# A change to a kernel

A Trainium2 kernel in raw Bass. Each change is traced through the code before it is run; then its result is given, and at the end why.

## The kernel

This version passes the check below. Parts that the changes do not touch are left out, as marked.

~~~python
from contextlib import ExitStack
import numpy as np
import concourse.bass as bass
from concourse import mybir
ALU=mybir.AluOpType; ACT=mybir.ActivationFunctionType; AX=mybir.AxisListType
F32=mybir.dt.float32; I32=mybir.dt.int32; U32=mybir.dt.uint32; BF16=mybir.dt.bfloat16
P=128; D=64; M=16384; NT=M//P; EPS=1e-5
HALVES=[(0,slice(0,D)),(1,slice(D,P))]
GI=16
AI=32
T=256; C=64; NC=T//C; LANES=2; ITERS=64//2//LANES
DECAY=-0.6065306597126334
PE_STEPS="xg proj glin zz ss vtok gtk BKt At bon G1 G2 L p2 x2 p4 x4 p8 x8 EE MKV E2 Z0 Z1 W W1T Sp0 O0 U1 Sp1 O1 U2 Sp2 O2 U3 O3 h0 yT wo".split()
ACT_STEPS="xs th za sgt tw ta t1 sq e1 e3 lnk rn V gts BKs Ats bons p2s p4s p8s EEs MKVs E2s Z0s W1Ts S1 S2 S3 Os osq lnv rstd h0s yTs".split()
# ... lines 15 to 21 stand in the diff
CW=64; NCH=RC//CW; NB=3; FPC=2
OOB=float(1<<20)
BIG=1e30
ROW=24
KBIAS=0x20000000
LOC=11; XL=7
NV=2*NT; CA=960; NCA=CA//CW; PA=P*CA; CB=RC-CA
PARTS=((0,64),(64,128))
NORMS=(((0,32),(32,64)),((64,96),(96,128)))
# ... lines 31 to 37 left out
        self.ps=banks; self.pe=pe; self.act=act; self.dve=dve; self.first=first
# ... lines 39 to 49 left out
def sort_plan():
    net=[kind for kind,d,up in network()]+["move"]
    at=0; ready=0.0
    def take(now,most):
        nonlocal at,ready
        n=m=0
        while n<most and at<len(net) and now>=ready:
            now+=2.4; n+=1
            if net[at]=="move": ready=now+20.0; m+=1
            at+=1
        return n,m
# ... lines 61 to 68 left out
def prog(nc, x, embT_d, w1T_d, tb1_d, w2T_d, rows_d, proj_d, wv_d, ag_d, lora_d, bg_d, wo_d, cols_d,
         gam_d, wr_d, br_d, w1_d, b1_d, w2_d, b2_d, qkv_d, proj1_d, wg_d, att_d, lw1_d, lb1_d, lw2_d, lb2_d, fin_d, edges, out):
    with ExitStack() as ctx:
        sb=lambda n,s,d=F32: ctx.enter_context(nc.sbuf_tensor(n,s,d))
        pt=lambda n,s,d=F32: ctx.enter_context(nc.psum_tensor(n,s,d))
        sem=lambda n: ctx.enter_context(nc.semaphore(n))
# ... lines 75 to 78 left out
        H=sb("h_res",[P,NT,D]); ident=sb("ident",[P,P]); ones_f=sb("ones_f",[P,P])
        A0=0; C0=12164; D0=31620; TOTAL=42300; S0=TOTAL-2*RC
        arena=sb("arena",[P,TOTAL])
        def bump(off,end):
            at=[off]
            def take(shape,dt=F32):
                n=int(np.prod(shape)); n=n if dt!=BF16 else (n+1)//2
                v=arena[:,at[0]:at[0]+n]; at[0]+=n
                assert at[0]<=end,(at[0],end)
                if dt!=F32: v=v.bitcast(dt)
                if len(shape)==2: v=v.rearrange("p (a b) -> p a b",b=shape[1])
                if len(shape)==3: v=v.rearrange("p (a b c) -> p a b c",b=shape[1],c=shape[2])
                return v
            take.at=at
            return take
        PS=[pt(f"bank{k}",[P,512]) for k in range(8)]
# ... lines 95 to 115 left out
        s_ld=sem("edges_loaded"); s_const=sem("constants_ready"); s_v=sem("dve_step"); s_key=sem("keys_ready")
        s_sd=sem("sort_block_ready"); s_st=sem("sort_block_stored"); s_sl=sem("sort_block_loaded")
        s_ks=sem("keys_and_pivots_stored"); s_fr=sem("row_edges_loaded"); s_sp=sem("row_steps_ready"); s_sm=sem("row_steps_multiplied"); s_sq=sem("pivots_counted"); s_i2=sem("search_indices_ready"); s_ln=[sem(f"search_rows_gathered_{b}") for b in range(2)]; s_lu=sem("search_rows_used"); s_kr=sem("keys_rearranged"); s_gx=sem("edge_sources_ready")
        s_eps=sem("end_positions_ready"); s_ep=sem("end_positions_stored"); s_epl=sem("start_positions_loaded"); s_zf=sem("zeros_for_terms_ready"); s_zs=sem("terms_zeroed")
        s_gi=sem("scatter_positions_ready"); s_ri=sem("row_indices_ready"); s_ads=sem("dst_terms_scattered"); s_adl=sem("dst_terms_loaded"); s_d0=sem("first_dst_gathered")
        s_gat=[sem(f"gathered_{k}") for k in range(NB)]; s_sum=sem("sums_ready"); s_sst=[sem(f"sums_stored_{k}") for k in range(NB)]
        s_ga=[sem(f"early_gathered_{b}") for b in range(2)]; s_spl=[sem(f"early_spilled_{b}") for b in range(2)]
        s_al=[sem(f"early_loaded_{b}") for b in range(2)]; s_ast=[sem(f"early_sums_stored_{b}") for b in range(2)]; s_am=sem("attn1_constants_set")
        s_xa=sem("exp_arguments_ready"); s_xd=sem("exp_done"); s_ct=sem("carry_ready"); s_cp=sem("carry_transposed"); s_ca=sem("carry_exp_arguments"); s_ce=sem("carry_exp_done")
        s_fg=sem("first_ends_gathered"); s_fw2=sem("first_ends_ready"); s_fs=sem("first_ends_scattered"); s_eg=[sem(f"ends_gathered_{g}") for g in range(NT//32)]
        s_na=sem("node_exp_arguments"); s_ne=sem("node_exp_done")
        TA=PARTS[0][1]
        def spans(*ivs):
            ivs=[list(iv) for iv in ivs]
            def take(shape,dt=F32):
                n=int(np.prod(shape))
                for iv in ivs:
                    if iv[0]+n<=iv[1]:
                        iv[0]+=n
                        return bump(iv[0]-n,iv[0])(shape,dt)
                assert False,(shape,ivs)
# ... lines 137 to 139 left out
        first=bump(AX0,AX0+2*CW*ROW)
# ... lines 141 to 152 left out
        s_tv=sem("table_variance")
# ... lines 154 to 157 left out
        L=[]
        for l in range(LANES):
            B=Lane(PS[4*l:4*l+4],sem(f"pe_step_{l}"),sem(f"act_step_{l}"),sem(f"dve_step_{l}"),1); L.append(B)
            B.ld=sem(f"tokens_loaded_{l}"); B.tk=tks[l]
# ... lines 162 to 171 left out
        s_w=sem("weights_loaded"); s_c=sem("masks_ready");
        s_t=sem("table_matmul"); s_ta=sem("table_act"); s_tt=sem("table_ready"); s_out=sem("out_stored"); s_z=sem("zeros_ready"); s_g=sem("pool_chain")
        col=lambda n: cols[:,COLS.index(n):COLS.index(n)+1]
        STEPS=dict(pe=PE_STEPS,act=ACT_STEPS,dve=DVE_STEPS)
        def mk(eng,me):
            def wait(l,i,*names):
                for e,st,sm in (("pe",PE_STEPS,L[l].pe),("act",ACT_STEPS,L[l].act),("dve",DVE_STEPS,L[l].dve)):
                    at=[st.index(nm.split(":")[1]) for nm in names if nm.split(":")[0]==e]
                    if at: eng.wait_ge(sm,i*len(st)+max(at)+(2 if e=="dve" else 1))
            return wait
        halves=HALVES
        s_mc=sem("layer_masks_and_node_iota_ready")
        con=bump(W0,W2)
# ... lines 185 to 193 stand in the diff
        lst=sb("ln_stat",[P,4,NT])
        s_la=sem("norm_to_act"); s_lb=sem("norm_from_act"); s_lc=sem("norm_log")
        def lanes(pref,n,banks,first=0):
            return [Lane(PS[l*banks:(l+1)*banks],sem(f"{pref}_pe_{l}"),sem(f"{pref}_act_{l}"),sem(f"{pref}_dve_{l}"),first) for l in range(n)]
        big=bump(A0,A0+3072); xTp=[rows_at(A0+3072,(t1-t0)//2,P) for t0,t1 in PARTS]
        take=bump(C0+8192,AX0)
        GC=40; lgs=take([GC,8]); t8=take([GC,8]); q0=take([GC,8]); q1=take([GC,8]); lg2=take([GC,8])
        m1=take([GC]); m2=take([GC]); i1=take([GC]); dd0=take([GC]); w12=take([2,GC]); iom=take([8])
        wfa=take([NT+4,8]); gT=take([5,512])
        FL=[]
        for l in range(2):
            B=Lane(PS[4*l:4*l+4],None,None,None,0); FL.append(B)
            B.hT=big([2,512]); B.acc=take([2,512]); B.tm=(take,big)[l]([2,512])
            B.G=bump(C0+4096*l,C0+4096*l+4096)([2,4,512])
            B.h,B.y,B.bk=(sem(f"ffn0_{n}_{l}") for n in ("hidden","expert_out","turned_back"))
            B.ge,B.mu,B.ad,B.ha=(sem(f"ffn0_{n}_{l}") for n in ("gelu","gated","added","result_added"))
            B.gl=[sem(f"ffn0_gates_loaded_{l}{b}") for b in range(2)]
        s_xn=sem("ffn0_norm_half"); s_xt=sem("ffn0_turned"); s_xs=sem("ffn0_turned_copied"); s_lg=sem("ffn0_logits"); s_gd=sem("ffn0_gate_difference"); s_gt=sem("ffn0_gate_tanh")
        s_gw=sem("ffn0_gates"); s_wt=sem("ffn0_gates_turned"); s_ws=sem("ffn0_gates_copied"); s_gst=[sem(f"ffn0_gates_stored_{c}") for c in range(2)]; NK=NT//8
        AL=lanes("attn1",4,2,first=1); take=bump(C0+8192,AX0)
# ... lines 214 to 222 stand in the diff
            B.xT=take([512]); B.hT=take([2,512]); B.ys=take([2,512])
        s_xst=[sem("xT_stored_0"),sem("xT_stored_1")]; s_tst=[sem("table_stored_0"),sem("table_stored_1")]
        s_xld=[sem("xT_loaded_0"),sem("xT_loaded_1")]; s_yst=[[sem(f"y{q}_stored_{l}") for l in range(2)] for q in range(2)]
        s_fw=sem("layer0_weights_loaded"); s_w2=sem("layer1_weights_loaded")
        def need(eng,B,steps,i,*names,gate=False):
            for e,sm in (("pe",B.pe),("act",B.act),("dve",B.dve)):
                at=[steps[e].index(nm.split(":")[1]) for nm in names if nm.split(":")[0]==e]
                if at: eng.wait_ge(sm,i*len(steps[e])+max(at)+1+(B.first if e=="dve" else 0))
        def ended(eng,L,steps,iters):
            for B in L:
                for e,sm in (("pe",B.pe),("act",B.act),("dve",B.dve)):
                    eng.wait_ge(sm,iters*len(steps[e])+(B.first if e=="dve" else 0))
# ... lines 235 to 246 left out
        s_th=sem("gate_difference_ready"); s_tw=sem("gate_tanh_ready"); s_yl=[sem("y_loaded_0"),sem("y_loaded_1")]; s_yu=sem("y_used"); s_fn=sem("tokens_ready"); s_fv=sem("final_variance"); s_fl=sem("final_log"); s_fr2=sem("final_rstd")
        s_fin=sem("final_rows_loaded")
# ... lines 249 to 253 left out
        x4=xTd.rearrange("(n p) t -> p n t",p=D); y4=yd.rearrange("(n p) (q f) -> p n q f",p=P,q=2)
        @block.sync
        def _(sp):
# ... lines 257 to 265 left out
            sp.dma_start(ad_e.rearrange("(p a b) f -> p a (b f)",p=P,a=16),zfill.unsqueeze(1).broadcast_to((P,16,512))).then_inc(s_zs,16)
            sp.dma_start(tbl.rearrange("(p a b) f -> p a (b f)",p=P,a=8),zfill[:,0:384].unsqueeze(1).broadcast_to((P,8,384))).then_inc(s_zs,16)
            moved=[0]
            def sort_moves(count):
                for _ in range(count):
                    moved[0]+=1; n=moved[0]
                    sp.wait_ge(s_sd,n)
                    if n<=2*XL:
                        k=merge_at((n+1)//2,(n+1)%2)
                        sp.dma_start(sort2,K[k]).then_inc(s_st,16)
                        sp.wait_ge(s_st,16*n)
                        sp.dma_start(K[1-k].rearrange("p (q l) -> p q l",l=16),sortx).then_inc(s_sl,16)
            sort_moves(sum(m for row in REC_AT for _,m in row))
            for l in range(LANES):
                sp.wait_ge(L[l].ld,16*(ITA+1))
                sp.wait_ge(L[l].dve,ITA*len(DVE_STEPS)+1); sp.wait_ge(L[l].pe,ITA*len(PE_STEPS)); sp.wait_ge(L[l].act,ITA*len(ACT_STEPS))
            for dst,src in [(fgam,gam_d),(fwr,wr_d),(fbr,br_d),(fw1,w1_d),(fb1,b1_d),(fw2,w2_d)]:
                sp.dma_start(dst,src).then_inc(s_fw,16)
            with nc.allow_non_contiguous_dma(reason="one bias per partition"):
# ... lines 285 to 291 stand in the diff
            for part,(t0,t1) in enumerate(PARTS):
                k0,k1=t0//8,t1//8; b0,b1=k0//2,k1//2
                if part==0: sort_moves(sum(m for _,m in PRE_AT))
                sp.wait_ge(s_ws,b1)
                for j in range(4): sp.dma_start(gd[j,:,b0:b1,:],gT[32*j:32*j+8,0:b1-b0,:]).then_inc(s_gst[part],16)
                sp.wait_ge(s_xt,k1); sp.wait_ge(s_gst[part],64)
                for k in range(k0,k1):
                    for l,B in enumerate(FL):
                        if k>=2: sp.wait_ge(B.mu,4*(k-1))
                        for h,s in HALVES:
                            sp.dma_start(B.G[s,k%2,:,:],gd[(k%2)*2+l].rearrange("(q a) b t -> a q b t",a=2)[h^l,:,k//2,:].unsqueeze(0).broadcast_to((D,4,512))).then_inc(B.gl[k%2],16)
                    if part==0 and k: sort_moves(sum(m for _,m in FFN_AT[k-1]))
                if part==0:
                    sort_moves(2*XL+1-moved[0])
                    sp.dma_start(keys2,K[0]).then_inc(s_ks,16)
                    sp.dma_start(pvp[1:P,:],pv[0:P-1,:]).then_inc(s_ks,16)
                    sp.dma_start(ep_d[0:1].unsqueeze(0),zrow[:,:]).then_inc(s_ep,16)
                    sp.wait_ge(s_ks,32)
                    with nc.allow_non_contiguous_dma(reason="one word per row"):
                        sp.dma_start(prevk[1:P,0:1],keys_d[0:PA-CA].rearrange("(p c) -> p c",c=CA)[:,CA-1:CA]).then_inc(s_fr,16)
                        sp.dma_start(prevk[:,1:2],keys_d[PA-1:NE-1].rearrange("(p c) -> p c",c=CB)[:,0:1]).then_inc(s_fr,16)
                        sp.dma_start(klast[:,:],keys_d[PA-1:PA].unsqueeze(0).bitcast(I32)).then_inc(s_fr,16)
# ... lines 314 to 327 stand in the diff
                        sp.dma_start(ep_d[1:NV*P+1].rearrange("(t q) -> q t",q=P),endp).then_inc(s_ep,16)
                        sp.wait_ge(s_ep,32)
                        sp.dma_start(startp,ep_d[0:NV*P].rearrange("(t q) -> q t",q=P)).then_inc(s_epl,16)
            def y_load(i):
                for l in range(2):
                    if i: need(sp,YL[l],Y_STEPS,i-1,"pe:h3")
                    sp.dma_start(YL[l].xT[0:D].unsqueeze(1),x4[:,i*2+l:i*2+l+1,:]).then_inc(s_xld[l],16)
# ... lines 335 to 363 left out
            def y_in(i,first):
                for b in range(2):
                    if not first: sp.wait_ge(s_yu,2*i+b-1)
                    sp.dma_start(yb[b],yv[:,bass.ds((i*2+b)*8,8),:]).then_inc(s_yl[b],16)
# ... lines 368 to 371 left out
            sp.dma_start(out.rearrange("(n p) f -> p n f",p=P), H[:,:,:]).then_inc(s_out,16)
            sp.wait_ge(s_out,16)
        @block.gpsimd
        def _(pool):
            G=nc.gpsimd; n=[0]
            def lk(ins):
                n[0]+=1; ins.then_inc(s_g,1); pool.wait_ge(s_g,n[0])
# ... lines 379 to 407 left out
            for r in range(8):
                if r>=2: pool.wait_ge(s_lu,r-1)
                rows=land[r%2].rearrange("p (t w) -> p t w",w=64)
                for u in range(32):
                    t=32*r+u
                    G.indirect_dma_start(out=rows[:,u,:],out_offset=None,in_=keysb,in_offset=bass.IndirectOffsetOnAxis(ap=idx2[:,t:t+1],axis=0)).then_inc(s_ln[r%2],16)
            pool.wait_ge(s_gx,1)
            stored=pool.value_load(glim[0:1,0:1],min_val=16*PARTS[0][1]//8,max_val=16*GI)
            for l in range(2):
                pool.wait_ge(s_tst[l],stored)
# ... lines 418 to 422 left out
            for j in range(NCA):
                if j>=2: pool.wait_ge(s_spl[j%2],16*(j//2))
                for c in range(CW):
                    G.indirect_dma_start(out=early_b[j%2][:,c,:],out_offset=None,in_=tbl,
                        in_offset=bass.IndirectOffsetOnAxis(ap=gidx[:,j*CW+c:j*CW+c+1],axis=0)).then_inc(s_ga[j%2],16)
                    if j and c==CW//4: spill(j-1)
# ... lines 429 to 435 stand in the diff
                            in_=nodeG[:,t,20:24],in_offset=None,bounds_check=NE-1,oob_is_err=False).then_inc(s_ads,16)
            for l in range(2): pool.wait_ge(s_tst[l],16*GI)
            pool.wait_ge(s_ri,1)
            for h in range(2): G.indirect_dma_start(out=dst0[:,h,:],out_offset=None,in_=tbl,in_offset=bass.IndirectOffsetOnAxis(ap=didx[:,h:h+1],axis=0)).then_inc(s_d0,16)
            for j in range(NCH-NCA):
                if j>=NB: pool.wait_ge(s_sst[j%NB],16*(j//NB))
                for c in range(CW):
                    G.indirect_dma_start(out=rch[:,j%NB,c,:],out_offset=None,in_=tbl,
                        in_offset=bass.IndirectOffsetOnAxis(ap=gidx[:,CA+j*CW+c:CA+j*CW+c+1],axis=0)).then_inc(s_gat[j%NB],16)
            for b in range(2): pool.wait_ge(s_ast[b],16*len(range(b,NCA,2)))
            for k in range(NB): pool.wait_ge(s_sst[k],16*len(range(k,NCH-NCA,NB)))
            for h in range(2): G.indirect_dma_start(out=fixr[:,h,:],out_offset=None,in_=sums_d,in_offset=bass.IndirectOffsetOnAxis(ap=fidx[:,h:h+1],axis=0)).then_inc(s_fg,16)
            pool.wait_ge(s_fw2,1)
            for h in range(2): G.indirect_dma_start(out=sums_d,out_offset=bass.IndirectOffsetOnAxis(ap=fidx[:,h:h+1],axis=0),in_=fixr[:,h,:],in_offset=None).then_inc(s_fs,16)
            pool.wait_ge(s_fs,32)
            for t in range(NT):
                for h,at in ((0,ends),(1,ends2)):
                    G.indirect_dma_start(out=at[:,t,:],out_offset=None,in_=sums_d,in_offset=bass.IndirectOffsetOnAxis(ap=eidx[:,h*NT+t:h*NT+t+1],axis=0)).then_inc(s_eg[t//GT],16)
        @block.tensor
        def _(pe):
# ... lines 456 to 466 left out
            def it(i):
                def step(fn):
                    for l in range(LANES):
                        B=L[l]
                        r=fn(l,B,lambda *n: wait(l,i,*n))
                        r.then_inc(B.pe,1)
# ... lines 473 to 508 left out
                def each(o,a,b,l,B):
# ... lines 510 to 555 left out
                def x4(l,B,w):
# ... lines 557 to 647 left out
            for part,(t0,t1) in enumerate(PARTS):
                xn,xTa=xnp[part],xTp[part]; k0,k1=t0//8,t1//8
                if part: recurrence(1)
                half=lambda g: [c for c,(a,b) in enumerate(NORMS[part]) if a<=8*g<b][0]
                def turned(g):
                    pe.wait_ge(s_xn,2*part+half(g)+1)
                    if g>=k0+2: pe.wait_ge(s_xs,g-1)
# ... lines 655 to 667 left out
                pe.wait_ge(s_gw,2*part+2); pe.wait_ge(s_xs,k1)
# ... lines 669 to 676 left out
                def hidden(l,n):
                    B=FL[l]; s=HALVES[l][1]
                    if n>=8*k0+2: pe.wait_ge(B.ge,n-1)
                    mm(B.ps[n%2][:,:],fw1[s,n%8,:],xTa[s,4*(n//8-k0):4*(n//8-k0)+4,:].rearrange("p u t -> p (u t)")).then_inc(B.h,1)
                def expert(l,n):
                    B=FL[l]; e=n%8; k=n//8; q=e//2; m=5*k+(0,1,3,4)[q]
                    if e%2==0:
                        if q<2 and k>k0: pe.wait_ge(B.mu,4*k-1+q)
                        if q==2: pe.wait_ge(B.mu,4*k+2)
                        if q==3: pe.wait_ge(B.ha,k) if k>k0 else pe.wait_ge(B.mu,4*k+1)
                    pe.wait_ge(B.ge,n+1)
                    mm(B.ps[2+m%2][HALVES[(e%2)^l][1],:],fw2[:,e,:],B.hT[:,n%2,:]).then_inc(B.y,1)
                def back(l,k):
                    B=FL[l]; m=5*(k+1)+2
                    pe.wait_ge(B.ad,3*k+3); pe.wait_ge(B.mu,4*k+5 if k+1<k1 else 4*k1)
# ... lines 692 to 702 left out
                for B in FL: pe.wait_ge(B.ha,k1); pe.wait_ge(B.ge,8*k1)
                if part==0:
                    for c in range(32):
                        b=c//2
                        pe.wait_ge(s_sp,c+1)
                        if c%2==0 and b>=8: pe.wait_ge(s_sq,b-7)
                        for u in range(8):
                            k=8*(c%2)+u
                            mm(PS[b%8][:,k*32:(k+1)*32],stp[c%2][:,u*P:(u+1)*P],dph[:,:],True,False)
# ... lines 712 to 718 stand in the diff
                        for B in AL:
                            need(pe,B,A_STEPS,i,*names)
                            fn(B).then_inc(B.pe,1)
                    def xT(B):
                        pe.wait_ge(B.dve,i*len(A_STEPS["dve"])+1)
                        return mm(B.ps[0][0:D,0:P],B.xs,ident[:,:])
                    step(xT,"act:xs")
# ... lines 726 to 737 left out
                    step(PT,"act:ex","dve:sb")
                    def pv(B):
                        for h,s in HALVES:
                            for g in range(4):
                                r=mm(B.ps[0][s,384+g*16:384+(g+1)*16],B.PT[:,g,h*D:(h+1)*D],B.V[:,h,g*16:(g+1)*16])
                        return r
                    step(pv,"act:PTs","dve:vb")
# ... lines 745 to 764 stand in the diff
                    for t in range(4): r=mm(four(B.ps[2+e//2][:,:])[:,t,(e%2)*D:(e%2+1)*D],B.hT[:,e%2,t*P:(t+1)*P],lw2[:,e,:])
                    return r
                for k,e in [("h",0),("h",1),("y",0),("h",2),("y",1),("h",3),("y",2),("y",3)]:
                    for l,B in enumerate(YL):
                        if k=="h":
                            if e==0: pe.wait_ge(s_xld[l],16*i+16)
                            elif l: need(pe,B,Y_STEPS,i,f"act:g{e-1}")
# ... lines 772 to 786 left out
        def _(act):
# ... lines 788 to 800 left out
            def it(i):
                def step(fn,*need):
                    for l in range(LANES):
                        wait(l,i,*need)
                        fn(L[l]).then_inc(L[l].act,1)
                for l in range(LANES):
                    wait(l,i,"dve:oneh")
                    act.dma_start(L[l].tk[:,:],xr[bass.ds((i+1)*LANES+l,1),:].broadcast_to((P,512))).then_inc(L[l].ld,16)
# ... lines 809 to 849 left out
            nl=[0]
            def norm_act(part):
                xn,sq=xnp[part],sqp[part]
                log_and_exp()
                for a,b in NORMS[part]:
                    h=slice(a,b)
                    nl[0]+=1; act.wait_ge(s_la,nl[0])
                    A.activation(sq[:,h,:],xn[:,h,:],ACT.Square).then_inc(s_lb,1)
                    nl[0]+=1; act.wait_ge(s_la,nl[0])
                    A.activation(lst[:,2,h],lst[:,1,h],ACT.Ln,scale=1.0/D,bias=eps[:,0:1]).then_inc(s_lc,1)
                    act.wait_ge(s_lc,nl[0]//2)
                    A.activation(lst[:,3,h],lst[:,2,h],ACT.Exp,scale=-0.5).then_inc(s_lb,1)
            for part,(t0,t1) in enumerate(PARTS):
                xn,xTa=xnp[part],xTp[part]; k0,k1=t0//8,t1//8
# ... lines 864 to 866 left out
                for g in range(k0,k1):
                    act.wait_ge(s_xt,g+1)
                    A.activation(xTa[:,4*(g-k0):4*(g-k0)+4,:].rearrange("p u t -> p (u t)"),PS[g%2][:,:],ACT.Identity,scale=fgam[:,0:1],bias=fgam[:,1:2]).then_inc(s_xs,1)
                for c in range(2):
                    act.wait_ge(s_gd,2*part+c+1)
                    gc=NORMS[part][c][1]-NORMS[part][c][0]
                    A.activation(dd0[:,0:gc],dd0[:,0:gc],ACT.Tanh,scale=0.5).then_inc(s_gt,1)
                for b in range(k0//2,k1//2):
                    act.wait_ge(s_wt,b+1)
                    A.copy(gT[:,b-k0//2,:],PS[(4,5,0,1)[(b-k0//2)%4]][:,:]).then_inc(s_ws,1)
                for n in range(8*k0,8*k1):
                    for B in FL:
                        act.wait_ge(B.h,n+1)
                        if n>=8*k0+2: act.wait_ge(B.y,n-1)
                        A.activation(B.hT[:,n%2,:],B.ps[n%2][:,:],ACT.Gelu,bias=fb1[:,n%8:n%8+1]).then_inc(B.ge,1)
                for B in FL: act.wait_ge(B.ha,k1)
                norm_act(part)
                with act.Fori(t0//4,t1//4) as i:
                    def step(fn,*names):
                        for l,B in enumerate(AL):
                            need(act,B,A_STEPS,i,*names)
                            fn(B,l).then_inc(B.act,1)
                    def xs(B,l):
                        return A.copy(B.xs.unsqueeze(1),xn[:,bass.ds(i*4+l,1),:])
                    step(xs)
                    step(lambda B,l:A.copy(B.xT[0:D],B.ps[0][0:D,0:P]),"pe:xT")
                    def q(B,l):
                        A.copy(B.Q[0:D,0:D],B.ps[0][0:D,P:P+D]); return A.copy(B.Q[D:P,D:P],B.ps[0][D:P,P:P+D])
                    step(q,"pe:qkv")
                    step(lambda B,l:A.activation(B.E,B.E,ACT.Exp,scale=8**-0.5),"dve:sb")
                    step(lambda B,l:A.copy(B.PT.rearrange("p a b -> p (a b)"),B.ps[1][:,:]),"pe:PT")
# ... lines 898 to 921 stand in the diff
                        for B in YL:
                            need(act,B,Y_STEPS,i,f"pe:h{u}")
                            A.activation(B.hT[:,u%2,:],B.ps[u%2][:,:],ACT.Gelu,bias=lb1[:,u:u+1]).then_inc(B.act,1)
                act.wait_ge(s_xa,j+1)
# ... lines 926 to 930 left out
            for g in range(NG):
# ... lines 932 to 934 left out
                A.activation(F.nx,F.nx,ACT.Exp).then_inc(s_ne,1)
                act.wait_ge(s_fv,g+1)
                A.activation(F.st[:,2,:],F.st[:,1,:],ACT.Ln,scale=1.0/16,bias=eps[:,0:1]).then_inc(s_fl,1)
# ... lines 938 to 942 left out
        def _(dve):
            V=nc.vector; n=[0]
            def lk(ins):
                n[0]+=1; ins.then_inc(s_v,1); dve.wait_ge(s_v,n[0])
# ... lines 947 to 961 left out
            V.tensor_scalar(K[0],K[1],sgn[:,0:1],None,ALU.mult).then_inc(s_key,1)
# ... lines 963 to 994 left out
            def norm(dst,k):
                lk(V.tensor_reduce(tst[:,2:4],h0,AX.X,ALU.add))
                lk(V.tensor_scalar(tst[:,2:4],tst[:,2:4],1.0/D,None,ALU.mult))
                lk(V.tensor_tensor(dst,h0,tst[:,2:4].unsqueeze(2).broadcast_to((P,2,D)),ALU.subtract))
                lk(V.tensor_tensor(tm[:,:,:],dst,dst,ALU.mult))
                lk(V.tensor_reduce(tst[:,2:4],tm[:,:,:],AX.X,ALU.add))
                V.tensor_scalar(tst[:,2:4],tst[:,2:4],1.0/D,EPS,ALU.mult,ALU.add).then_inc(s_tv,1)
                dve.wait_ge(s_ta,3+2*k)
                lk(V.tensor_tensor(dst,dst,tst[:,0:2].unsqueeze(2).broadcast_to((P,2,D)),ALU.mult))
# ... lines 1004 to 1015 left out
            def exchange(d,up):
# ... lines 1017 to 1021 left out
                else:
                    x,y=(t.rearrange("p (g u b w d) -> p g u b w d",u=2,b=up//(2*d),w=2,d=d) for t in (x,y))
                    for u in range(2):
                        V.tensor_tensor(y[:,:,u,:,0,:],x[:,:,u,:,0,:],x[:,:,u,:,1,:],ALU.max if u else ALU.min)
                        last=V.tensor_tensor(y[:,:,u,:,1,:],x[:,:,u,:,0,:],x[:,:,u,:,1,:],ALU.min if u else ALU.max)
# ... lines 1027 to 1051 left out
            def it(i):
                def burst(k):
                    if i<ITA: steps_of(REC_AT[i][k])
                def step(fn,*need):
                    for l in range(LANES):
                        wait(l,i,*need)
                        fn(L[l],l).then_inc(L[l].dve,1)
# ... lines 1059 to 1103 left out
            def recurrence(run,each=lambda i: None):
# ... lines 1105 to 1107 left out
                for i in range(i0,i1):
                    it(i); each(i)
                for l in range(LANES):
                    dve.wait_ge(L[l].ld,16*(i1+1))
                    dve.wait_ge(L[l].pe,i1*len(PE_STEPS)); dve.wait_ge(L[l].act,i1*len(ACT_STEPS)); dve.wait_ge(L[l].dve,i1*len(DVE_STEPS)+1)
            recurrence(0)
            lk(V.memset(eps[:,:],EPS))
# ... lines 1115 to 1122 stand in the diff
                    lk(V.tensor_reduce(lst[:,0,h],src[:,h,:],AX.X,ALU.add))
                    V.scalar_tensor_tensor(out=dst[:,h,:],in0=row(0),scalar=-1.0/D,in1=src[:,h,:],op0=ALU.mult,op1=ALU.add).then_inc(s_la,1)
                    nl[0]+=1; nb[0]+=1; dve.wait_ge(s_la,nl[0]); dve.wait_ge(s_lb,nb[0])
                    V.tensor_reduce(lst[:,1,h],sq[:,h,:],AX.X,ALU.add).then_inc(s_la,1)
# ... lines 1127 to 1133 stand in the diff
                dve.wait_ge(s_sm,2*b+2)
                lk(V.tensor_tensor(cnt,v[:,:,1:32],startp[:,ts].unsqueeze(2).broadcast_to((P,16,31)),ALU.is_le))
                lk(V.tensor_reduce(r2[:,ts],cnt,AX.X,ALU.add))
                V.scalar_tensor_tensor(out=r1[:,ts],in0=v[:,:,0],scalar=32.0,in1=r2[:,ts],op0=ALU.mult,op1=ALU.add).then_inc(s_sq,1)
            def pivots():
# ... lines 1139 to 1157 left out
            def keys_apart():
# ... lines 1159 to 1162 left out
                V.tensor_scalar(glim[:,:],glim[:,:],float(16*(GI-PARTS[0][1]//8)),float(16*PARTS[0][1]//8),ALU.mult,ALU.add).then_inc(s_gx,1)
            used=[0]; landed=[0,0]
            def search_round():
                r=used[0]; used[0]+=1; n=32
                landed[r%2]+=16*n; dve.wait_ge(s_ln[r%2],landed[r%2])
                t=n*r; ts=slice(t,t+n); v=land[r%2].rearrange("p (t w) -> p t w",w=64)
                below(t,n,64,v,v,r3)
                lk(V.tensor_scalar(r2[:,ts],r1[:,ts],64.0,None,ALU.mult))
                V.tensor_tensor(endp[:,ts],r2[:,ts],r3[:,ts],ALU.add).then_inc(s_lu,1)
                dve.wait_ge(s_lu,r+1)
                if r==7:
                    lk(V.tensor_scalar(r1[:,:],endp[:,:],-1.0,0.0,ALU.add,ALU.max))
                    V.tensor_copy(eidx[:,:],r1[:,:]).then_inc(s_eps,1)
# ... lines 1176 to 1209 left out
            V.tensor_scalar(iom,iot[:,:],-8.0,None,ALU.add)
            h8=lambda t: t.unsqueeze(2).broadcast_to((P,8,D))
            sc=lambda B: B.ps[1][:,:].rearrange("p (h j) -> p h j",h=8)
            for part,(t0,t1) in enumerate(PARTS):
                xn,xTa=xnp[part],xTp[part]; k0,k1=t0//8,t1//8
# ... lines 1215 to 1221 stand in the diff
                if part==0:
                    V.tensor_copy(i2[0:D],ident[0:D,0:D]); V.tensor_copy(i2[D:P],ident[D:P,D:P])
                    dve.wait_ge(s_fw,16*10)
                for c,(ta,tb) in enumerate(NORMS[part]):
                    gw_=tb-ta; lgs_,t8_,q0_,q1_,lg2_=(t[:,0:gw_,:] for t in (lgs,t8,q0,q1,lg2)); m1_,m2_,i1_,dd_=(t[:,0:gw_] for t in (m1,m2,i1,dd0))
                    g8=lambda t: t.unsqueeze(2).broadcast_to((P,gw_,8)); r8=lambda t: t.unsqueeze(1).broadcast_to((P,gw_,8))
                    dve.wait_ge(s_lg,tb//8)
                    for l in range(2): last=V.tensor_tensor(lgs_.rearrange("p (v l) e -> p v l e",l=2)[:,:,l,:],PS[(2,6)[c]+l][:,0:4*gw_].rearrange("p (t e) -> p t e",e=8),fbr.unsqueeze(1).broadcast_to((P,gw_//2,8)),ALU.add)
# ... lines 1230 to 1238 left out
                    dve.wait_ge(s_gt,2*part+c+1)
# ... lines 1240 to 1249 left out
                for k in range(k0,k1):
                    for q in range(4):
# ... lines 1252 to 1254 left out
                        for l,B in enumerate(FL):
# ... lines 1256 to 1261 left out
                            V.scalar_tensor_tensor(out=B.tm[:,q%2,:] if q else B.acc[:,k%2,:],in0=B.ps[2+m%2][:,:],scalar=fb2[l][:,q:q+1],in1=B.G[:,k%2,q,:],op0=ALU.add,op1=ALU.mult).then_inc(B.mu,1)
                        if q:
                            for l,B in enumerate(FL):
                                dve.wait_ge(B.mu,4*k+q+1)
                                if q>1: dve.wait_ge(B.ad,3*k+q-1)
                                V.tensor_tensor(B.acc[:,k%2,:],B.acc[:,k%2,:],B.tm[:,q%2,:],ALU.add).then_inc(B.ad,1)
                        if part==0: steps_of(FFN_AT[k][q])
                for l in range(2): result(l,k1-1)
                for B in FL: dve.wait_ge(B.ha,k1); dve.wait_ge(B.y,8*k1); dve.wait_ge(B.ge,8*k1)
                if part==0:
                    steps_of((LEFT,0))
                    pivots()
                norm(part,H,xn)
                if part==0: keys_apart()
                if part==0:
# ... lines 1277 to 1285 stand in the diff
                    if part==0: last.then_inc(B.dve,1); dve.wait_ge(B.dve,1)
# ... lines 1287 to 1293 stand in the diff
                            need(dve,B,A_STEPS,i,*names)
                            fn(B,l).then_inc(B.dve,1)
                    step(lambda B,l:V.tensor_tensor(B.K,B.ps[0][:,P+D:2*P].unsqueeze(1).broadcast_to((P,8,D)),h8(hmask),ALU.mult),"act:q")
                    def vb(B,l):
                        v=lambda t: t.rearrange("p (g e d) -> p g e d",g=8,e=2)
                        return V.tensor_tensor(v(B.V.rearrange("p w f -> p (w f)")),v(B.ps[0][:,2*P:3*P]),vmask.unsqueeze(1).unsqueeze(3).broadcast_to((P,8,2,8)),ALU.mult)
                    step(vb,"pe:qkv")
                    step(lambda B,l:V.tensor_reduce(B.mx,sc(B),AX.X,ALU.max),"pe:sc")
                    step(lambda B,l:V.tensor_tensor(B.E,sc(B),h8(B.mx),ALU.subtract),"dve:mx")
                    step(lambda B,l:V.tensor_reduce(B.rs,B.E,AX.X,ALU.add),"act:ex")
                    step(lambda B,l:V.reciprocal(B.rs,B.rs),"dve:sm")
                    step(lambda B,l:V.tensor_tensor(B.o.rearrange("p (h d) -> p h d",h=8),B.ps[0][:,384:448].rearrange("p (h d) -> p h d",h=8),B.rs.unsqueeze(2).broadcast_to((P,8,8)),ALU.mult),"pe:pv","dve:rc")
                    def hh(B,l):
                        v=H[:,bass.ds(i*4+l,1),:]
# ... lines 1308 to 1329 stand in the diff
                V.memset(carry[:,b,0:20],0.0)
                lk(V.memset(carry[:,b,20:24],-BIG))
            for b in range(2): dve.wait_ge(s_spl[b],16*len(range(b,NCA,2)))
            for B in YL: V.memset(B.ys[:,0,0:1],0.0).then_inc(B.dve,1)
            def bias1(i):
                for q in range(2):
                    for l,B in enumerate(YL):
# ... lines 1337 to 1339 left out
                        V.tensor_tensor(v(B.ys[:,q,:]),v(B.ps[2+q][:,:]),b4(lb2[:,2*q:2*q+2,:].rearrange("p a b -> p (a b)")),ALU.add).then_inc(B.dve,1)
            head=lambda f: f//4 if f<16 else f-16
            for n_,(kind,j) in enumerate(STEPS_E):
                for i in FFN1_AT[n_]: bias1(i)
                ea=kind=="early"; c0=j*CW if ea else CA+j*CW; cs=slice(c0,c0+CW)
                R=late_b[j%2] if ea else rch[:,j%NB,:,:]
# ... lines 1346 to 1350 left out
                for f in range(4):
                    last=V.tensor_tensor_scan(adx[:,cs,f],cont[:,cs],adx[:,cs,f],0.0 if j==0 else adx[:,c0-1,f:f+1],ALU.mult,ALU.add)
# ... lines 1353 to 1358 left out
                for f in range(4):
                    last=V.tensor_tensor_scan(mm_[:,1:CW+1,f],neg[:,cs],ee[:,:,f],cin[:,20+f:21+f],ALU.add,ALU.max)
# ... lines 1361 to 1369 left out
                for f in range(20):
                    last=V.tensor_tensor_scan(R[:,:,f],xe[:,0,:,head(f)],R[:,:,f],cin[:,f:f+1],ALU.mult,ALU.add)
# ... lines 1372 to 1374 left out
            for h,cr in enumerate((carry[:,(NCA-1)%2,:],carry[:,2+(NCH-NCA-1)%2,:])):
# ... lines 1376 to 1378 left out
                last=V.tensor_copy(rowx[:,h,2,:],rowk[:,h,6:7].broadcast_to((P,20)))
            last.then_inc(s_ct,1)
# ... lines 1381 to 1403 left out
            for h in range(2):
                for k,t in ((0,fixr[:,h,:]),(1,crow[:,h,0,:])):
                    V.tensor_tensor(f4(t[:,0:16]),f4(t[:,0:16]),w4(h,k),ALU.mult)
                    last=V.tensor_tensor(t[:,16:20],t[:,16:20],fixw[:,h,k,:],ALU.mult)
# ... lines 1408 to 1410 left out
            for g in range(NG):
# ... lines 1412 to 1423 left out
                V.tensor_tensor(F.nx[:,2],esf[:,ts,:],F.den,ALU.subtract).then_inc(s_na,1)
# ... lines 1425 to 1441 left out
                V.tensor_reduce(F.st[:,1,:],F.asq,AX.X,ALU.add).then_inc(s_fv,1)
# ... lines 1443 to 1464 left out
                for u in range(GT//8):
                    k=g*(GT//8)+u; b=k%2
                    dve.wait_ge(s_yl[b],16*(k//2)+16)
                    V.tensor_tensor(ey(yt),ey(yb[b]),F.wf4[:,u*8:u*8+8,:].unsqueeze(3).broadcast_to((P,8,4,D)),ALU.mult).then_inc(s_yu,1)
# ... lines 1469 to 1475 left out
def kernel(**q):
# ... lines 1477 to 1481 left out
    two=lambda w: _np.concatenate([w,w],0)
# ... lines 1483 to 1485 left out
    part=lambda p: {n[len(p):]:v for n,v in a.items() if n.startswith(p)}
    tok,g,f,t,m=part('L0_tok_'),part('L0_attn_'),part('L0_ffn_'),part('L1_attn_'),part('L1_ffn_')
    ins=dict(x=_np.concatenate([a['x'],_np.zeros((4,256),a['x'].dtype)]),embT=tok['emb_table'].T,w1T=tok['W1'][:,:64].T,tb1=c(tok['b1']),w2T=tok['W2'].T,
# ... lines 1489 to 1494 left out
        lw1=m['W1'].transpose(1,0,2),lb1=m['b1'].T,lw2=m['W2'].transpose(1,0,2),lb2=rep(m['b2']),
# ... lines 1496 to 1506 left out
~~~

## The check

Each version is built for the chip and then run in the instruction-level simulator with its race detector on. The run must end, and the outputs must be finite and agree with the reference within bounds. A version can fail by a data race, a semaphore race, a deadlock, NaN or inf, wrong values, a read of memory that it has not written, or a refusal by the build. The simulator fills memory that was never written with NaN and refuses most reads of bytes that still belong to an earlier tile.

## Change 1, to the kernel above

~~~diff
--- before.py
+++ after.py
@@ -15,7 +15,6 @@
 DVE_STEPS="oneh sg w cs ssm kn A R b0 B kp K rk g1 g2 l o d1 d2 d4 d8 bv gb gtb gtw Z1 W U1 U2 U3 mu oc var on og yb h".split()
 COLS="b_w b_a k_k k_a r_k mr mw mk mv ma mg b_w2 b_a2 hk_a nk_a".split()
 A_STEPS=dict(pe="xT qkv sc PT pv oT pj".split(), act="xs xTs q ex PTs oTs".split(), dve="kb vb mx sb sm rc on h".split())
-G_STEPS=dict(pe="xT hg".split(), act="xs xTs hgs".split(), dve="ms rs md rd".split())
 Y_STEPS=dict(pe=["h0","h1","y0","h2","y1","h3","y2","y3"], act=[f"g{e}" for e in range(4)], dve=["b0","b1"])
 NE=262144; EC=NE//P
 RC=EC
@@ -185,9 +184,9 @@
         fgam=con([2]); fwr=con([8]); fbr=con([8]); fw1=con([8,P]); fb1=con([8]); fw2=con([8,D]); fb2=[con([4]),con([4])]; i2=con([D])
         con2=bump(W2,PR0)
         aw=con2([3*D]); ap=con2([D]); hmask=con2([8]); vmask=con2([2])
-        gw=con2([16]); gatt=con2([2,16]); lw1=con2([4,P]); lb1=con2([4]); lw2=con2([4,D]); lb2=con2([4,D])
+        gatt=con2([2,16]); lw1=con2([4,P]); lb1=con2([4]); lw2=con2([4,D]); lb2=con2([4,D])
         iot=sb("iota8",[P,8]); iom4=sb("iota_below_four",[P,4]); iot_i=sb("iota8_i",[P,8],I32); mk_i=sb("mask_iota",[P,2],I32); mkf=sb("mask_iota_f",[P,2])
-        eps=sb("eps",[P,1])
+        eps=sb("eps",[P,1]); gw=sb("graph_weights",[P,ROW])
         rows_at=lambda at,n,w: arena[:,at:at+n*w].rearrange("p (a b) -> p a b",b=w)
         xnp=[rows_at(C0-t0*D,NT,D) for t0,t1 in PARTS]
         sqp=[rows_at(C0+8192-t0*D,NT,D) for t0,t1 in PARTS]
@@ -214,9 +213,8 @@
         for B in AL:
             B.xs=take([D]); B.xT=take([P]); B.Q=take([P]); B.K=take([8,D]); B.V=take([2,D]); B.E=take([8,D])
             B.PT=take([4,P]); B.mx=take([8]); B.rs=take([8]); B.o=take([D]); B.oT=take([P])
-        GL=lanes("gat",2,4,first=1); take=bump(C0+8192,AX0)
-        for B in GL:
-            B.xs=take([4,D]); B.xT=take([512]); B.tm=take([4,16])
+        gxT=bump(C0+12864,AX0)([max(t1-t0 for t0,t1 in PARTS)//4,2*P])
+        s_gn=sem("node_norm_half"); s_gt=sem("node_turned"); s_gx=sem("node_turned_copied"); s_gh=sem("node_products"); s_gr=sem("node_rows_copied")
         xe=PS[5][:,:].rearrange("p (k c f) -> p k c f",k=2,f=4)
         YL=lanes("ffn1",2,4,first=1); YL[1].ps=[PS[4],PS[4],PS[6],PS[7]]; take=bump(E0+NT*ROW,W2)
         for B in YL:
@@ -285,7 +283,7 @@
                 for l in range(2):
                     for h,s in HALVES: sp.dma_start(fb2[l][s],b2_d.rearrange("(q a) d -> a d q",a=2)[h^l]).then_inc(s_fw,16)
             sp.wait_ge(s_zs,32)
-            for dst,src in [(aw[0:D+1],qkv_d),(ap[0:D+1],proj1_d),(gw[0:D],wg_d),(gatt,att_d),(lw1[0:D],lw1_d),(lb1,lb1_d),(lw2,lw2_d),(lb2,lb2_d)]:
+            for dst,src in [(aw[0:D+1],qkv_d),(ap[0:D+1],proj1_d),(gw[0:D,0:16],wg_d),(gw[D:P,0:16],wg_d),(gatt,att_d),(lw1[0:D],lw1_d),(lb1,lb1_d),(lw2,lw2_d),(lb2,lb2_d)]:
                 sp.dma_start(dst,src).then_inc(s_w2,16)
             x4=xTd.rearrange("(n p) t -> p n t",p=D)
             t4=tbl.rearrange("(n p) f -> p n f",p=P)
@@ -314,14 +312,14 @@
                     for c0,c1,p0,n in SPANS:
                         sp.dma_start(K[1][:,c0:c1],keys_d[p0:p0+P*n].rearrange("(p c) -> p c",p=P)).then_inc(s_kr,16)
                 for B in FL: sp.wait_ge(B.ha,k1); sp.wait_ge(B.gl[0],16*k1); sp.wait_ge(B.gl[1],16*k1)
-                with sp.Fori(k0,k1) as i:
-                    for l in range(2):
-                        need(sp,GL[l],G_STEPS,i,"act:xTs")
-                        sp.dma_start(x4[:,bass.ds(i*2+l,1),:],GL[l].xT[0:D].unsqueeze(1)).then_inc(s_xst[l],16)
-                        need(sp,GL[l],G_STEPS,i,"dve:rd")
-                        sp.dma_start(t4[:,bass.ds((i*2+l)*4,4),:],nodeG[:,bass.ds((i*2+l)*4,4),:]).then_inc(s_tst[l],16)
-                ended(sp,GL,G_STEPS,k1)
-                for l in range(2): sp.wait_ge(s_xst[l],16*k1); sp.wait_ge(s_tst[l],16*k1)
+                for b in range(t0//4,t1//4):
+                    sp.wait_ge(s_gr,b+1)
+                    sp.dma_start(t4[:,4*b:4*b+4,:],nodeG[:,4*b:4*b+4,:]).then_inc(s_tst[b%2],16)
+                sp.wait_ge(s_gx,t1//4)
+                for b in range(t0//4,t1//4):
+                    for h,s in HALVES:
+                        sp.dma_start(x4[:,b,:].rearrange("d (u a p) -> d u a p",u=2,a=2)[:,:,h,:],gxT[s,b-t0//4,:].rearrange("d (u p) -> d u p",u=2)).then_inc(s_xst[b%2],16)
+                for l in range(2): sp.wait_ge(s_xst[l],32*k1); sp.wait_ge(s_tst[l],16*k1)
                 if part==0:
                     sp.wait_ge(s_eps,1)
                     with nc.allow_non_contiguous_dma(reason="node order"):
@@ -429,7 +427,7 @@
             spill(NCA-1)
             pool.wait_ge(s_gi,1); pool.wait_ge(s_zs,32)
             for t0,t1 in PARTS:
-                ended(pool,GL,G_STEPS,t1//8)
+                pool.wait_ge(s_gr,t1//4)
                 for h in range(2):
                     for t in range(t0,t1):
                         G.indirect_dma_start(out=ad_e,out_offset=bass.IndirectOffsetOnAxis(ap=sidx[:,h*NT+t:h*NT+t+1],axis=0),
@@ -712,7 +710,7 @@
                             r=mm(PS[b%8][:,k*32:(k+1)*32],stp[c%2][:,u*P:(u+1)*P],dpl[:,:],False,True)
                         r.then_inc(s_sm,1)
                     pe.wait_ge(s_sq,16)
-                    pe.wait_ge(s_w2,16*8)
+                    pe.wait_ge(s_w2,16*9)
                 pe.wait_ge(s_am,part+1)
                 with pe.Fori(t0//4,t1//4) as i:
                     def step(fn,*names):
@@ -745,20 +743,22 @@
                     step(lambda B: mm(B.ps[0][0:D,0:P],B.o,ident[:,:]),"dve:on")
                     step(lambda B: mm(B.ps[0][:,448:512],B.oT[0:D+1],ap[0:D+1]),"act:oTs")
                 ended(pe,AL,A_STEPS,t1//4)
-                with pe.Fori(k0,k1) as i:
-                    def step(fn,*names):
-                        for B in GL:
-                            need(pe,B,G_STEPS,i,*names)
-                            fn(B).then_inc(B.pe,1)
-                    def xT(B):
-                        for t in range(4): r=mm(B.ps[0][0:D,t*P:(t+1)*P],B.xs[:,t,:],ident[:,:])
-                        return r
-                    step(xT,"act:xs")
-                    def hg(B):
-                        for t in range(4): r=mm(B.ps[1][:,t*16:(t+1)*16],B.xT[0:D,t*P:(t+1)*P],gw[0:D])
-                        return r
-                    step(hg,"act:xTs")
-                ended(pe,GL,G_STEPS,k1)
+                g0,g1=t0//4,t1//4
+                for b in range(g0,g1+1):
+                    if b<g1:
+                        pe.wait_ge(s_gn,2*part+[c for c,(a,z) in enumerate(NORMS[part]) if a<=4*b<z][0]+1)
+                        if b>=g0+4: pe.wait_ge(s_gx,b-3)
+                        for u in range(2): r=nc.tensor.transpose(PS[b%4][:,u*P:(u+1)*P],xn[:,4*b+2*u:4*b+2*u+2,:].rearrange("p a d -> p (a d)"),ident[:,:])
+                        r.then_inc(s_gt,1)
+                    if b>g0:
+                        c=b-1
+                        pe.wait_ge(s_gx,c+1)
+                        if c>=g0+4: pe.wait_ge(s_gr,c-3)
+                        for t in range(4):
+                            s=HALVES[t%2][1]
+                            r=mm(PS[4+c%4][:,t*ROW:(t+1)*ROW],gxT[s,c-g0,(t//2)*P:(t//2+1)*P],gw[s,:])
+                        r.then_inc(s_gh,1)
+                pe.wait_ge(s_gx,g1); pe.wait_ge(s_gr,g1)
             with pe.Fori(0,GI) as i:
                 def h(e,B): return mm(B.ps[e%2][:,:],lw1[0:D,e,:],B.xT[0:D])
                 def y(e,B):
@@ -898,24 +898,10 @@
                     step(lambda B,l:A.copy(B.oT[0:D],B.ps[0][0:D,0:P]),"pe:oT")
                 ended(act,AL,A_STEPS,t1//4)
                 norm_act(part)
-                def gat(i,first):
-                    def step(fn,*names):
-                        for l,B in enumerate(GL):
-                            need(act,B,G_STEPS,i,*names)
-                            fn(B,l).then_inc(B.act,1)
-                    step(lambda B,l:A.copy(B.xs,xn[:,bass.ds((i*2+l)*4,4),:]))
-                    def xTs(B,l):
-                        if not first: act.wait_ge(s_xst[l],16*i)
-                        return A.copy(B.xT[0:D],B.ps[0][0:D,:])
-                    step(xTs,"pe:xT")
-                    def hgs(B,l):
-                        return A.copy(nodeG[:,bass.ds((i*2+l)*4,4),0:16],B.ps[1][:,0:D].rearrange("p (t f) -> p t f",t=4))
-                    step(hgs,"pe:hg")
-                if part==0: gat(0,True)
-                with act.Fori(k0 or 1,k1) as i:
-                    gat(i,False)
-                ended(act,GL,G_STEPS,k1)
-                for l in range(2): act.wait_ge(s_xst[l],16*k1)
+                for b in range(t0//4,t1//4):
+                    act.wait_ge(s_gt,b+1)
+                    A.copy(gxT[:,b-t0//4,:],PS[b%4][:,0:2*P]).then_inc(s_gx,1)
+                for l in range(2): act.wait_ge(s_xst[l],32*k1)
             for j in range(NCH):
                 for i in FFN1_AT[j]:
                     for u in range(4):
@@ -1115,8 +1101,8 @@
             dve.wait_ge(s_mc,1)
             lk(V.tensor_copy(iot[:,:],iot_i[:,:]))
             lk(V.tensor_scalar(iom4[:,:],iot[:,0:4],-8.0,None,ALU.add))
-            nl=[0]; nb=[0]; nx=[0]
-            def norm(part,src,dst,each=None):
+            nl=[0]; nb=[0]; nx=[0]; ng=[0]
+            def norm(part,src,dst,each=None,seen=None):
                 sq=sqp[part]
                 for a,b in NORMS[part]:
                     h=slice(a,b); row=lambda k: lst[:,k,h].unsqueeze(2).broadcast_to((P,b-a,D))
@@ -1127,7 +1113,7 @@
                     nl[0]+=1; nb[0]+=1; dve.wait_ge(s_lb,nb[0])
                     last=V.tensor_tensor(dst[:,h,:],dst[:,h,:],row(3),ALU.mult)
                     if each is None: lk(last)
-                    else: last.then_inc(each,1); nx[0]+=1; dve.wait_ge(each,nx[0])
+                    else: last.then_inc(each,1); seen[0]+=1; dve.wait_ge(each,seen[0])
             b4=lambda t: t.unsqueeze(1).broadcast_to((P,4)+tuple(t.shape[1:]))
             def pivots_counted(b):
                 ts=slice(16*b,16*b+16); v=PS[b%8][:,:].rearrange("p (t k) -> p t k",k=32)
@@ -1215,7 +1201,7 @@
                 if part: recurrence(1,scatter_positions)
                 norm(part,H,xn)
                 if part==0: steps_of(PRE_AT[0])
-                norm(part,xn,xn,s_xn)
+                norm(part,xn,xn,s_xn,nx)
                 if part==0: steps_of(PRE_AT[1])
                 V.tensor_scalar(iom,iot[:,:],-8.0,None,ALU.add)
                 V.memset(wfa[:,t0:t1+4,:],0.0)
@@ -1277,9 +1263,12 @@
                     lk(V.tensor_scalar(mk_i[:,1:2],mk_i[:,0:1],63,3,ALU.bitwise_and,ALU.logical_shift_right))
                     lk(V.tensor_scalar(mk_i[:,0:1],mk_i[:,0:1],6,None,ALU.logical_shift_right))
                     lk(V.tensor_copy(mkf[:,:],mk_i[:,:]))
-                    dve.wait_ge(s_w2,16*8)
+                    dve.wait_ge(s_w2,16*9)
                     V.tensor_scalar(hmask,iot[:,:],mkf[:,1:2],None,ALU.is_equal)
                     V.tensor_scalar(vmask,iot[:,0:2],mkf[:,0:1],None,ALU.is_equal)
+                    for k in range(2):
+                        lk(V.tensor_tensor(AL[0].K[:,0,0:16],gw[:,0:16],gatt[:,k,:],ALU.mult))
+                        lk(V.tensor_reduce(gw[:,16+4*k:20+4*k],AL[0].K[:,0,0:16].rearrange("p (g e) -> p g e",g=4),AX.X,ALU.add))
                 for B in AL:
                     V.memset(B.xT[D:D+1],1.0); V.memset(B.oT[D:D+1],1.0)
                     V.memset(B.Q[0:D,D:P],0.0); last=V.memset(B.Q[D:P,0:D],0.0)
@@ -1287,7 +1276,7 @@
                 V.memset(eps[:,:],EPS).then_inc(s_am,1)
                 dve.wait_ge(s_am,part+1)
                 for i in range(t0//4,t1//4):
-                    if part==0 and i in (4,6,9,11,13,15): search_round()
+                    if part==0 and i in (2,4,6,8,10,12,14): search_round()
                     if part: row_edges(i-t0//4)
                     def step(fn,*names):
                         for l,B in enumerate(AL):
@@ -1308,22 +1297,14 @@
                         return V.tensor_tensor(v,v,B.ps[0][:,448:512].unsqueeze(1),ALU.add)
                     step(hh,"pe:pj")
                 ended(dve,AL,A_STEPS,t1//4)
+                norm(part,H,xn,s_gn,ng)
                 if part==0:
                     while used[0]<8: search_round()
-                norm(part,H,xn)
-                if part==0:
-                    for B in GL: V.memset(B.tm,0.0).then_inc(B.dve,1)
-                with dve.Fori(k0,k1) as i:
-                    def step(fn,*names):
-                        for l,B in enumerate(GL):
-                            need(dve,B,G_STEPS,i,*names)
-                            if not names[1:]: dve.wait_ge(B.dve,i*len(G_STEPS["dve"])+1)
-                            fn(B,l).then_inc(B.dve,1)
-                    for k,(m,r_) in enumerate((("hgs","ms"),("hgs","md"))):
-                        step(lambda B,l:V.tensor_tensor(B.tm,nodeG[:,bass.ds((i*2+l)*4,4),0:16],b4(gatt[:,k,:]),ALU.mult),"act:hgs",*(["dve:rs"] if k else []))
-                        step(lambda B,l:V.tensor_reduce(nodeG[:,bass.ds((i*2+l)*4,4),16+4*k:20+4*k],B.tm.rearrange("p t (g e) -> p t g e",g=4),AX.X,ALU.add),f"dve:{r_}")
-                ended(dve,GL,G_STEPS,k1)
-                for l in range(2): dve.wait_ge(s_xst[l],16*k1)
+                for b in range(t0//4,t1//4):
+                    dve.wait_ge(s_gh,b+1)
+                    V.tensor_copy(nodeG[:,4*b:4*b+4,:],PS[4+b%4][:,0:4*ROW].rearrange("p (t f) -> p t f",t=4)).then_inc(s_gr,1)
+                dve.wait_ge(s_gr,t1//4)
+                for l in range(2): dve.wait_ge(s_xst[l],32*k1)
             lk(V.tensor_tensor(esf,nodeG[:,:,16:20],nodeG[:,:,20:24],ALU.add))
             lk(V.scalar_tensor_tensor(out=esf,in0=esf,scalar=0.2,in1=esf,op0=ALU.mult,op1=ALU.max))
             for b in (1,3):
~~~

### Trace

1. Hunks in order.
 - `G_STEPS` goes.
 - `gw` moves out of `con2` into its own [P,24] tensor, 96 bytes per partition.
 - The `GL` lanes go. In come `gxT` at C0+12864 ([16,256] floats) and five semaphores: `s_gn`, `s_gt`, `s_gx`, `s_gh`, `s_gr`.
 - sp loads `gw` in two halves (nine DMAs on `s_w2`). Its table and x4 stores are unrolled, on `s_tst` and `s_xst`.
 - pool waits `s_gr`.
 - PE waits `s_w2` at 144, then transposes pairs into banks 0-3 and multiplies into banks 4-7.
 - ACT copies banks 0-3 to `gxT`.
 - DVE: `norm` takes `seen`, `gw` gets columns 16:24, the search rounds move, and banks 4-7 are copied to `nodeG`.

2. DMA counts. Part 0 is t 0..64, so b=0..15 and k1=8. Each b sends one `s_tst[b%2]` increment of 16: 8 per parity, 128=16*8. Each b sends two on `s_xst[b%2]`: 256=32*8. Part 1 ends at 256 and 512. Pool's `stored` and `16*GI` thresholds still fit `s_tst`. `s_w2`: the list had 8 entries and now has 9, and both 16*9 waits match.

3. Space of `gxT`. It ends at C0+12864+4096=C0+16960. One AL lane is 64+128+128+512+128+512+512+8+8+64+128=2192 floats; four take 8768, ending at C0+16960 too. So `gxT` fits where the lanes fitted. The `sqp` block covers C0+8192..C0+12288 in part 0, below it. It overlaps AL lanes 2 and 3, among others, and ACT writes only after `ended(act,AL,A_STEPS,t1//4)`.

4. `gw` columns 16:24. DVE waits `s_w2` at 144, then each product and reduce passes through `lk`. PE reads `gw` in part 0 only after `s_gn`, incremented later by DVE. Scratch `AL[0].K` is free before the attention loop. [P,16] by [P,16] shapes agree, and the reduce gives [P,4]. Every row 0..127 is loaded. This closes.

5. New names: is each one unused before? The earlier printed lines hold `s_gx=sem("edge_sources_ready")` and `s_gt=sem("ffn0_gate_tanh")`. The new line assigns `s_gt=sem("node_turned")` and `s_gx=sem("node_turned_copied")` in the same function, before the engine blocks are written. Both Python names are rebound, so every user in the blocks takes the new semaphores: the old ones too.

6. Users of `s_gt` now: ACT's gate tanh `.then_inc(s_gt,1)` (twice per part), DVE `dve.wait_ge(s_gt,2*part+c+1)`, PE `r.then_inc(s_gt,1)` per transposed b, ACT `act.wait_ge(s_gt,b+1)`. Part 0: after the FFN gates the value is 2. At b=0 ACT waits for 1 and at b=1 for 2, both already met by its own tanh increments. At b=2 it waits for 3, which PE's first transpose meets. So ACT's copy of PS[b%4] is two transposes ahead of what it is meant to follow. The last, b=15, waits for 16, reached after PE's 14th.

7. Does another wait order that copy? ACT last waited on `s_lc` and `s_la` inside `norm_act`. Those come from DVE and ACT before the second half's `s_gn`, and nothing comes back from PE. For b=0 the first half's `s_gn` probably lets PE finish in practice, but no edge says so. ACT's read of bank 0 and PE's write of it are unordered. The Trainium skill's PSUM page makes two engines on one bank and quadrant at once an error, so this needs a wait.

8. Users of `s_gx`: DVE in `keys_apart` `.then_inc(s_gx,1)`, pool `wait_ge(s_gx,1)`, ACT's `gxT` copy, PE's `pe.wait_ge(s_gx,b-3)`, `pe.wait_ge(s_gx,c+1)` and `pe.wait_ge(s_gx,g1)`, sp's `sp.wait_ge(s_gx,t1//4)`. `keys_apart` runs in part 0 before attention, so the value is 1 when the graph section starts. PE at loop b=1, c=0 waits for 1, which is met. Its only other gate is `s_gn`>=1, the first norm half. It then reads `gxT[s,0,...]` while ACT may still be in the second half of `norm_act`, before its first copy. The read and ACT's write are unordered, and the order can come out wrong in fact: the bytes then are lane 2 of AL (offset 288 of that lane, in Q and K), stale but finite.

9. Middle trip c=7: PE waits for 8, met by DVE's one plus seven copies, so copy 7 is not covered. PE's reuse wait `s_gx`>=b-3 at b=4 wants 1 and is met with no copy of bank 0 done, so the transpose may overwrite a bank that ACT has yet to read. Last: sp's `s_gx`>=16 is met after copy 14, so the store of slice 15 can precede its write.

10. Part 1 of `s_gt`: it stands at 2+16=18, and DVE waits for 3 and 4 on the gate tanh. Both are met at once, so DVE reads `dd0` unordered with ACT's tanh. A second race, later.

11. Could the reuse make a semaphore race first? The shared increments are chained: ACT's tanhs lead through DVE's gates and `s_gn` to PE's transposes, and DVE's `s_gx` increment leads through the norm to ACT's copies. Which increment meets each early wait is therefore fixed. The fault lies in the data behind it. Is a deadlock possible? The surplus only makes waits pass sooner, and pool's `s_gx`>=1 is still met.

12. Remaining places. `norm(...,seen)`: `nx` for `s_xn` and `ng` for `s_gn` count 2 per part, and PE's `2*part+half+1` fits. `s_gh` and `s_gr` have no earlier printed user. Search rounds: seven in the loop and the last in the `while`, with `landed` self-counted. The `xn` pair transposes are [128,128] float32 into a float32 bank, legal. The product for odd t uses rows 64:128 of both `gxT` and `gw`, matching.

13. Ranking. The two names reused for live semaphores remove the order between PE and ACT on banks 0-3 and on `gxT` in part 0, on every schedule. Wrong values would follow from the stale reads, but the race detector meets the unordered accesses first. A semaphore race report is the nearest alternative. The forecast is a data race in the part 0 node projection, on PS[0] or `gxT`.

Verdict before the run: it fails with a data race (chance of passing: 3 in 100).

### Result

The version failed with a data race.

~~~text
PsumBankConflict: PSUM bank conflict (core 0): PE WRITE(bank4) and the earlier PE WRITE(bank4) both use PSUM bank 4, partitions 0-31, and nothing orders them: the earlier instruction is PE instruction #6984 and engine PE is only synchronized with PE instructions through #6979. PSUM collision: two Tensor Engine matmuls from different row tiles (stationary operands at SBUF partitions 0 and 64, tiling mode 64x128) write the same PSUM bank quadrant (partitions 0-127 and 0-127) without ordering. The PE array runs different row tiles of one tiling mode concurrently; on trn2 this is NRT error 1004 (PSUM_COLLISION) at 4 or more fp32 columns per matmul and silently wrong sums at 1-2 columns.
Prior Instruction I-16081 :  PE Matmult wait:S[node_turned_copied]>=1 out=[dt.float32@bank4_set:[[512, 128], [1, 24]]] in=[dt.float32@graph_weights_set:[[24, 64], [1, 24]], dt.float32@arena_set+25028:[[42300, 64], [1, 128]]] start_tensor_calc=True stop_tensor_calc=True tile_size=(64, 128) tile_position=(0, 0) 
Current Instruction I-16082 :  PE Matmult out=[dt.float32@bank4_set+24:[[512, 128], [1, 24]]] in=[dt.float32@graph_weights_set+1536:[[24, 64], [1, 24]], dt.float32@arena_set+2732228:[[42300, 64], [1, 128]]] start_tensor_calc=True stop_tensor_calc=True tile_size=(64, 128) tile_position=(64, 0) 
~~~

## Trying a fix

Both writes are PE matmuls of slice c=0 into bank 4. I-16081 (t=0) has its stationary `gxT` operand at partition 0 and writes columns 0:24. I-16082 (t=1) has it at 64 and writes columns 24:48. `s=HALVES[t%2][1]` alternates row tiles, while `PS[4+c%4]` keeps all four products in one bank, without a wait. The Trainium skill's PSUM page says disjoint columns do not prevent this collision. Step 12 checked only matching rows. The repair separates the row tiles: even t use banks 4 and 6, odd t banks 5 and 7, so neither product needs a wait for the other. The reuse wait becomes `c-1`, and DVE copies both banks before `s_gr`. The rebound `s_gt` and `s_gx` of steps 5 to 10 also get fresh names.

~~~diff
--- before.py
+++ after.py
@@ -215,5 +215,5 @@
             B.PT=take([4,P]); B.mx=take([8]); B.rs=take([8]); B.o=take([D]); B.oT=take([P])
         gxT=bump(C0+12864,AX0)([max(t1-t0 for t0,t1 in PARTS)//4,2*P])
-        s_gn=sem("node_norm_half"); s_gt=sem("node_turned"); s_gx=sem("node_turned_copied"); s_gh=sem("node_products"); s_gr=sem("node_rows_copied")
+        s_gn=sem("node_norm_half"); s_node_t=sem("node_turned"); s_node_x=sem("node_turned_copied"); s_gh=sem("node_products"); s_gr=sem("node_rows_copied")
         xe=PS[5][:,:].rearrange("p (k c f) -> p k c f",k=2,f=4)
         YL=lanes("ffn1",2,4,first=1); YL[1].ps=[PS[4],PS[4],PS[6],PS[7]]; take=bump(E0+NT*ROW,W2)
@@ -316,5 +316,5 @@
                     sp.wait_ge(s_gr,b+1)
                     sp.dma_start(t4[:,4*b:4*b+4,:],nodeG[:,4*b:4*b+4,:]).then_inc(s_tst[b%2],16)
-                sp.wait_ge(s_gx,t1//4)
+                sp.wait_ge(s_node_x,t1//4)
                 for b in range(t0//4,t1//4):
                     for h,s in HALVES:
@@ -748,16 +748,16 @@
                     if b<g1:
                         pe.wait_ge(s_gn,2*part+[c for c,(a,z) in enumerate(NORMS[part]) if a<=4*b<z][0]+1)
-                        if b>=g0+4: pe.wait_ge(s_gx,b-3)
+                        if b>=g0+4: pe.wait_ge(s_node_x,b-3)
                         for u in range(2): r=nc.tensor.transpose(PS[b%4][:,u*P:(u+1)*P],xn[:,4*b+2*u:4*b+2*u+2,:].rearrange("p a d -> p (a d)"),ident[:,:])
-                        r.then_inc(s_gt,1)
+                        r.then_inc(s_node_t,1)
                     if b>g0:
                         c=b-1
-                        pe.wait_ge(s_gx,c+1)
-                        if c>=g0+4: pe.wait_ge(s_gr,c-3)
+                        pe.wait_ge(s_node_x,c+1)
+                        if c>=g0+2: pe.wait_ge(s_gr,c-1)
                         for t in range(4):
                             s=HALVES[t%2][1]
-                            r=mm(PS[4+c%4][:,t*ROW:(t+1)*ROW],gxT[s,c-g0,(t//2)*P:(t//2+1)*P],gw[s,:])
+                            r=mm(PS[4+2*(c%2)+t%2][:,(t//2)*ROW:(t//2+1)*ROW],gxT[s,c-g0,(t//2)*P:(t//2+1)*P],gw[s,:])
                         r.then_inc(s_gh,1)
-                pe.wait_ge(s_gx,g1); pe.wait_ge(s_gr,g1)
+                pe.wait_ge(s_node_x,g1); pe.wait_ge(s_gr,g1)
             with pe.Fori(0,GI) as i:
                 def h(e,B): return mm(B.ps[e%2][:,:],lw1[0:D,e,:],B.xT[0:D])
@@ -900,6 +900,6 @@
                 norm_act(part)
                 for b in range(t0//4,t1//4):
-                    act.wait_ge(s_gt,b+1)
-                    A.copy(gxT[:,b-t0//4,:],PS[b%4][:,0:2*P]).then_inc(s_gx,1)
+                    act.wait_ge(s_node_t,b+1)
+                    A.copy(gxT[:,b-t0//4,:],PS[b%4][:,0:2*P]).then_inc(s_node_x,1)
                 for l in range(2): act.wait_ge(s_xst[l],32*k1)
             for j in range(NCH):
@@ -1303,5 +1303,6 @@
                 for b in range(t0//4,t1//4):
                     dve.wait_ge(s_gh,b+1)
-                    V.tensor_copy(nodeG[:,4*b:4*b+4,:],PS[4+b%4][:,0:4*ROW].rearrange("p (t f) -> p t f",t=4)).then_inc(s_gr,1)
+                    for h in range(2): last=V.tensor_copy(nodeG[:,4*b:4*b+4,:].rearrange("p (u a) f -> p u a f",a=2)[:,:,h,:],PS[4+2*(b%2)+h][:,0:2*ROW].rearrange("p (u f) -> p u f",u=2))
+                    last.then_inc(s_gr,1)
                 dve.wait_ge(s_gr,t1//4)
                 for l in range(2): dve.wait_ge(s_xst[l],32*k1)
~~~

Banks 4 and 6 now hold only row tile 0 products, and banks 5 and 7 only row tile 64 products. Slice c reuses the banks of c-2, and `s_gr>=c-1` covers that slice's copies. The new semaphore names restore the transpose and copy edges without changing counts or space. The new risk is the strided destination in `nodeG`. The moved search rounds, whose buffers are not printed, may hide another race. A pass is more likely than not. Chance of passing: 76 in 100.

The patched version passed the check.

The run confirms a version with both repairs; neither repair was run alone, so the renames are unproven on their own. The patched version was not run on a chip. The patch cures the fault and gives up reuse distance: product banks return after two slices, not four.

## Why change 1 failed

The rule that decides the case: different row tiles of one tiling mode may not write one bank and quadrant at the same time. It stands in the message and in the Trainium skill's PSUM page.

The old `hg` used only `B.xT[0:D]` and `gw[0:D]`, one row tile. That protected it.

A chip would be harmed too: at 24 fp32 columns per matmul the skill page gives error 1004 (measured with two row tiles).

The trace in hindsight. The forecast of a data race was right, but by a wrong cause: steps 5 to 10 blamed reused semaphore names, not row tiles. Step 12 was nearest, but stopped before the shared output bank.

Step 13 is false: it places the race "on PS[0] or `gxT`", whereas the message names two PE writes to bank 4. Step 9 is false in one claim, that at b=4 the transpose may overwrite a bank 0 that ACT has yet to read: at b=3 PE already waited for `s_gx>=3` (c=2), which with the one surplus increment needs two ACT copies, so bank 0 had been copied.

The second fault is real by the printed lines: `s_gt` and `s_gx` were rebound over live semaphores, so `s_gx>=1` was already met by `keys_apart`. The patched version names the new ones `s_node_t` and `s_node_x`, so it lacks this fault. No version with this fault alone was run, so whether the checker would report it is not shown.

To carry over. When a change splits matmul operands over partitions 0:64 and 64:128, check that the two row tiles never write one PSUM bank and quadrant at the same time, even where their columns are disjoint: give them different banks, or order the writes with a wait. When it adds semaphore names, also search the function for the same Python names.
